# A change to a kernel

A Trainium2 kernel in raw Bass. Each change is traced through the code before it is run; then its result is given, and at the end why.

## The inputs

From the reference program:

~~~python
kernel_name = 'mk_cond_resid_d4_seqx_r4_a2c222'
~~~

The reference program's inputs, by name, type and shape:

~~~text
x: float32 [8, 512, 256]
cond_1024: float32 [8, 256]
L0_cond_W1: float32 [256, 256]
L0_cond_b1: float32 [256]
L0_cond_W2: float32 [256, 256]
L0_cond_b2: float32 [256]
L1_cond_router_W: float32 [512, 8]
L1_cond_router_bias: float32 [8]
L1_cond_w1: float32 [256, 512]
L1_cond_w3: float32 [256, 512]
L1_cond_w2: float32 [512, 256]
L1_cond_W1e: float32 [8, 256, 256]
L1_cond_W2e: float32 [8, 256, 256]
L2_cond_Wx: float32 [256, 1024]
L2_cond_Wh: float32 [256, 1024]
L2_cond_b: float32 [1024]
L3_cond_W: float32 [256, 512]
L3_cond_b: float32 [256]
L3_cond_alpha: float32 [256]
~~~

## The kernel

This version passes the check below. Parts that the changes do not touch are left out, as marked.

~~~python
from contextlib import ExitStack
import numpy as np
import concourse.bass as bass
from concourse import mybir
F32, F16, BF16, U32 = mybir.dt.float32, mybir.dt.float16, mybir.dt.bfloat16, mybir.dt.uint32
ALU = mybir.AluOpType
ACT = mybir.ActivationFunctionType
AX = mybir.AxisListType
B, T, D = 8, 512, 256
P = 128
KD = D // P
STEPS = 16
TOK = STEPS * B
CHUNKS = T // STEPS
PART = STEPS // 2
PTOK = PART * B
PARTS = T // PART
HS, HE, E = 512, 256, 8
HB = KD * B
SCALE = 256.0
SHARED = 2
UNITS = SHARED + E
SUMS = UNITS - 1
ROUTE = 15
LAG = PART + 3
IG_TILES, FO_TILES = (0, 1, 6, 7), (2, 3, 4, 5)
TILES = [("ig", j) for j in range(4)] + [("fo", j) for j in range(4)]
FIRST_UP = STEPS + PART - 1
def base(c):
    return STEPS * c - FIRST_UP
PIECES = {
    -14: [("router",)],
    0: [("up", 0, 0), ("up", 0, 1), ("up", 0, 2), ("up", 0, 3)],
    2: [("up", 1, 0), ("up", 1, 1)],
    3: [("up", 1, 2), ("up", 1, 3), ("up", 2, 0), ("up", 2, 1)],
    4: [("down", 0, 0), ("down", 0, 1)],
    5: [("up", 3, 0), ("up", 3, 1)],
    6: [("down", 1, 0), ("down", 1, 1)],
    7: [("down", 2, 0), ("down", 2, 1), ("up", 4, 0)],
    8: [("up", 4, 1), ("down", 3, 0), ("down", 3, 1)],
    9: [("up", 5, 0), ("up", 5, 1)],
# ... lines 42 to 52 left out
}
for j in range(8):
    PIECES[23 + j] = [("gate", 1, j)]
ORDER = {"gate": 0, "down": 1, "up": 1, "turn": 2, "router": 3}
UP_END = {0: 0, 1: 3, 2: 3, 3: 5, 4: 8, 5: 9, 6: 11, 7: 12, 8: 13, 9: 15}
GLU_AT = (1, 4)
HID_HI_AT, HID_AT = (2, 5), (3, 5)
SUM_EARLY_AT = {2: 8, 3: 9, 4: 11, 5: 12, 6: 14, 8: 16, 9: 18}
SUM_LATE_AT = {1: 7, 7: 15}
HID_LO_AT = {0: 3, 1: 5, 2: 5, 3: 6, 4: 9, 5: 10, 6: 12, 7: 13, 8: 14, 9: 16}
X1_AT, X1_SPLIT_AT, LOGITS_AT, POW_AT, ROUTING_AT = -16, -15, -13, -8, -7
X2_AT = 19
Z_AFTER, SCAN_INPUTS_AFTER, Y_AFTER = PART, PART + 2, LAG + PART
BEGIN, END = base(0) + X1_AT, T + Y_AFTER
def live(s):
    return [(c, s - base(c)) for c in range(CHUNKS) if X1_AT <= s - base(c) <= 30]
def part_at(s, after):
    p, more = divmod(s - after, PART)
    return p if more == 0 and 0 <= p < PARTS else None
def wait(eng, sem, count):
    if count > 0:
        eng.wait_ge(sem, count)
def build(nc, x, cond, vec_cols, L0_W1, L0_W2, router_W, router_b, w1, w3, w2, W1e, W2e,
          Wx, Wh, bias_rows, L3_W, out):
    with ExitStack() as ctx:
        def sb(name, shape, dt=F32):
            return ctx.enter_context(nc.sbuf_tensor(name, shape, dt))
        def pb(name, shape):
            return ctx.enter_context(nc.psum_tensor(name, shape, F32))
        def sem(name):
            return ctx.enter_context(nc.semaphore(name))
        def pair(name, shape):
            return sb(name + "_hi", shape, F16), sb(name + "_lo", shape, F16)
# ... lines 86 to 88 left out
        NB = 5 * KD
# ... lines 90 to 94 left out
        routerW = sb("routerW", [P, 2 * KD, E])
# ... lines 96 to 107 left out
        router_p = pair("router", [P, KD, E])
# ... lines 109 to 127 left out
        x1T = sb("x1T", [P, 3, KD, TOK])
        x2T = sb("x2T", [P, 2, KD, TOK])
        x1_p, x2_p = pair("x1", [P, 2, KD, TOK]), pair("x2", [P, KD, TOK])
# ... lines 131 to 133 left out
        hid = sb("hid", [P, 3, 2 * TOK])
        hid_p = pair("hid", [P, 3, 2 * TOK])
# ... lines 136 to 150 left out
        denom_eps = sb("denom_eps", [P, 1])
        recip = sb("recip", [P, 1])
# ... lines 153 to 174 left out
        tok_ps = pb("tok_ps", [P, 512])
        scan_ps = pb("scan_ps", [P, KD, PTOK])
        w_cond, w_gate, w_vecs, w_bias = sem("w_cond"), sem("w_gate"), sem("w_vecs"), sem("w_bias")
        w_router = sem("w_router")
# ... lines 179 to 192 left out
        x2_ready, x2_high, x2_low = sem("x2_ready"), sem("x2_high"), sem("x2_low")
        router_done, logits_ready, exp_ready = sem("router_done"), sem("logits_ready"), sem("exp_ready")
        route = sem("route")
        up_done = sem("up_done")
        tanh_ready, glu_half, glu_done = sem("tanh_ready"), sem("glu_half"), sem("glu_done")
        gelu_done, hid_ready = sem("gelu_done"), sem("hid_ready")
# ... lines 199 to 209 left out
        y_ready = sem("y_ready")
        G = 3 * D
        every = slice(None)
        SPLITS = [("router", router_p, every, every, routerW[:, 0:KD], SCALE, (w_router, 16), -39)]
        for q in range(SHARED):
            cols, tiles = slice(2 * P * q, 2 * P * (q + 1)), slice(2 * q, 2 * (q + 1))
            SPLITS += [(f"w1_{q}", w1_p, every, cols, w1_sb, SCALE, (w_glu, 32), -38 + q),
                       (f"w3_{q}", w3_p, every, cols, w3_sb, SCALE, (w_glu, 32), -38 + q),
                       (f"w2_{q}", w2_p, tiles, every, w2_sb, SCALE, (w_glu_down, 16), (-21, -19)[q])]
        UP_SPLIT_AT = (0, 2, 4, 6, 7, 9, 10, 11)
        DOWN_SPLIT_AT = (5, 6, 8, 9, 10, 12, 13, 15)
# ... lines 221 to 225 left out
        for gate in range(4):
# ... lines 227 to 232 left out
        SPLITS.sort(key=lambda split: split[-1])
        def split_count(name):
            return [split[0] for split in SPLITS].index(name) + 1
        def splits_at(s):
            for n, (_, (hi, lo), mid, cols, src, factor, arrival, when) in enumerate(SPLITS):
                if when == s:
                    yield n + 1, src[:, mid, cols], hi[:, mid, cols], lo[:, mid, cols], factor, arrival
        def hid_free(eng, c, q):
            wait(eng, down_done, UNITS * c + q - 2)
        block = ctx.enter_context(nc.Block())
        @block.sync
        def _(sp):
            def load(dst, src, s):
                sp.dma_start(dst, src).then_inc(s, 16)
            def load_x(c):
                wait(sp, x1_ready, c - 1)
                sp.dma_start(x_in[:, c % 2], x[:, :, TOK * c:TOK * (c + 1)]).then_inc(x_here[c % 2], 16)
            load(gateW1[:, :, :], L0_W1.rearrange("(k p) n -> p k n", p=P), w_gate)
# ... lines 251 to 275 left out
        def _(pool):
# ... lines 277 to 288 left out
            pool.tensor_tensor(h_both[:, 0, :, 1, :], cond2[:, :, :], h_both[:, 0, :, 0, :], ALU.subtract)\
                .then_inc(lo_ready, 1)
            pool.tensor_tensor(s_lo[:, 0], condT[:, :, :], s_hi[:, 0], ALU.subtract).then_inc(s_lo_ready, 1)
            pool.tensor_tensor(leaked[:, :, :], condT[:, :, :], leak[:, :, :], ALU.mult).then_inc(leaked_ready, 1)
            def split_biases():
                links = [0]
                def link(ins):
                    links[0] += 1
                    ins.then_inc(bias_chain, 1)
                    pool.wait_ge(bias_chain, links[0])
# ... lines 299 to 311 left out
            for s in range(BEGIN, END + 1):
# ... lines 313 to 315 left out
                for c, v in live(s):
                    if v == X1_SPLIT_AT:
                        pool.wait_ge(x1_high, c + 1)
                        pool.tensor_tensor(x1_p[1][:, c % 2], x1T[:, c % 3], x1_p[0][:, c % 2], ALU.subtract)\
                            .then_inc(x1_low, 1)
                    if v == X2_AT:
                        pool.wait_ge(x2_high, c + 1)
                        pool.tensor_tensor(x2_p[1][:, :, :], x2T[:, c % 2], x2_p[0][:, :, :], ALU.subtract)\
                            .then_inc(x2_low, 1)
                p = part_at(s, Z_AFTER)
                if p is not None:
                    pool.wait_ge(z_ready, p + 1)
                    pool.tensor_tensor(z_p[1][:, :, :], z[:, p % 2].rearrange("p k t b -> p k (t b)"),
                                       z_p[0][:, :, :], ALU.subtract).then_inc(z_split, 1)
                for c, v in live(s):
                    for q in range(UNITS):
                        if v == HID_LO_AT[q]:
                            r = (UNITS * c + q) % 3
                            if q < SHARED:
                                pool.wait_ge(glu_done, SHARED * c + q + 1)
                            else:
                                pool.wait_ge(gelu_done, E * c + q - SHARED + 1)
                            pool.tensor_tensor(hid_p[1][:, r], hid[:, r], hid_p[0][:, r], ALU.subtract)\
                                .then_inc(hid_ready, 1)
                p = part_at(s, Y_AFTER)
                if p is not None:
                    wait(pool, y_stored[p % 2], 16 * (p // 2))
                    pool.wait_ge(s_hist_ready, PART * (p + 1))
                    pool.tensor_tensor(y[:, p % 2].rearrange("p k t b -> p (k t b)"),
                                       z[:, p % 2].rearrange("p k t b -> p (k t b)"),
# ... lines 346 to 352 left out
                if 0 <= scan < T - 1:
                    was = s_hist[:, scan // PART % 2, :, scan % PART, :]
                    pool.wait_ge(s_hist_ready, scan + 1)
                    pool.tensor_tensor(s_lo[:, (scan + 1) % 2], was, s_hi[:, (scan + 1) % 2], ALU.subtract)\
                        .then_inc(s_lo_ready, 1)
                    pool.tensor_tensor(leaked[:, :, :], was, leak[:, :, :], ALU.mult).then_inc(leaked_ready, 1)
        @block.scalar
        def _(act):
            def load(dst, src, s):
                act.dma_start(dst, src).then_inc(s, 16)
            load(condT[:, :, :], cond.rearrange("(k p) b -> p k b", p=P), w_cond)
            load(vecs[:, :, :], vec_cols, w_vecs)
# ... lines 365 to 367 left out
            def split_high(s):
                for _, src, hi, _, factor, arrival in splits_at(s):
                    act.wait_ge(*arrival)
                    act.activation(hi, src, ACT.Copy, scale=factor).then_inc(w_high, 1)
            act.wait_ge(consts, CONSTS)
            act.activation(table_in[:, :], cell_gates[:, 0, 3 * HB:3 * HB + 1], ACT.Gelu)
            for n in range(2):
                act.wait_ge(gate_pre, KD * (n + 1))
                act.activation(sig[:, n], pre[:, n], ACT.Tanh, scale=0.5).then_inc(gate_tanh_ready, 1)
            for s in range(BEGIN, END + 1):
                split_high(s)
                scan = s - LAG
                for c, v in live(s):
                    if v == X1_SPLIT_AT:
                        act.wait_ge(x1_ready, c + 1)
                        act.activation(x1_p[0][:, c % 2], x1T[:, c % 3], ACT.Copy).then_inc(x1_high, 1)
                    for q in range(SHARED):
                        if v == UP_END[q] + 1:
                            act.wait_ge(up_done, UNITS * c + q + 1)
                            act.activation(gate_tanh[:, q, :], up_ps[q][:, 0:2, :].rearrange("p a n -> p (a n)"),
                                           ACT.Tanh, scale=0.5 / SCALE).then_inc(tanh_ready, 1)
                    for q in range(SHARED, UNITS):
                        if v == UP_END[q] + 1:
                            r, sums = (UNITS * c + q) % 3, up_ps[q % 2][:, 0:2, :].rearrange("p a n -> p (a n)")
                            act.wait_ge(up_done, UNITS * c + q + 1)
                            hid_free(act, c, q)
                            act.activation(hid_p[0][:, r], sums, ACT.Gelu, scale=1.0 / SCALE)
                            act.activation(hid[:, r], sums, ACT.Gelu, scale=1.0 / SCALE).then_inc(gelu_done, 1)
                    if v == X2_AT:
                        act.wait_ge(x2_ready, c + 1)
                        wait(act, inputs_done, c)
                        act.activation(x2_p[0][:, :, :], x2T[:, c % 2], ACT.Copy).then_inc(x2_high, 1)
                if 0 <= s < T:
                    now, then = cell_gates[:, s % 2], cell_gates[:, (s + 1) % 2]
                    act.wait_ge(ig_summed, s + 1)
                    act.activation(now[:, 0:3 * HB], gate_sums[:, s % 2, 0:3 * HB], ACT.Tanh, scale=0.5 / SCALE)\
                       .then_inc(igf_act, 1)
                if 0 <= scan < T:
                    act.wait_ge(s_done, scan + 1)
                    act.activation(s_gate[:, :, :],
                                   scan_ps[:, :, scan % PART * B:(scan % PART + 1) * B], ACT.Tanh,
                                   scale=0.5 / SCALE).then_inc(s_sig, 1)
                if 0 <= s < T:
                    act.wait_ge(o_summed, s + 1)
                    act.activation(now[:, 4 * HB:5 * HB], gate_sums[:, s % 2, 3 * HB:4 * HB], ACT.Tanh,
                                   scale=0.5 / SCALE)
                    act.wait_ge(cell_done, s + 1)
                    act.activation(tanh_c[:, :], then[:, 3 * HB:4 * HB], ACT.Tanh, scale=0.5).then_inc(tanh_done, 1)
                if 0 <= scan < T:
                    act.wait_ge(s_pre_done, scan + 1)
                    if scan < T - 1:
                        act.activation(s_hi[:, (scan + 1) % 2], s_pre[:, :, :], ACT.Tanh).then_inc(s_hi_ready, 1)
                    act.activation(s_hist[:, scan // PART % 2, :, scan % PART, :], s_pre[:, :, :], ACT.Tanh)\
                       .then_inc(s_hist_ready, 1)
        @block.vector
        def _(dve):
            links = [0]
            def link(ins):
                links[0] += 1
                ins.then_inc(chain, 1)
                dve.wait_ge(chain, links[0])
            def split_low(s):
                for count, src, hi, lo, factor, arrival in splits_at(s):
                    dve.wait_ge(*arrival)
                    dve.wait_ge(w_high, count)
                    dve.scalar_tensor_tensor(out=lo, in0=src, scalar=factor, in1=hi, op0=ALU.mult,
                                             op1=ALU.subtract).then_inc(w_low, 1)
# ... lines 435 to 451 left out
            for n in range(2):
                dve.wait_ge(gate_ps_ready, n + 1)
                for o in range(KD):
                    dve.tensor_scalar(pre[:, n, o], tok_ps[:, HB * n + B * o:HB * n + B * (o + 1)],
                                      (1.0, 0.5)[n], vecs[:, n, o:o + 1], ALU.mult, ALU.add).then_inc(gate_pre, 1)
                dve.wait_ge(gate_tanh_ready, n + 1)
                if n == 0:
                    dve.wait_ge(gate_pre, KD)
                    dve.scalar_tensor_tensor(out=hid_gate[:, :, :], in0=sig[:, 0], scalar=1.0, in1=pre[:, 0],
                                             op0=ALU.add, op1=ALU.mult).then_inc(gate_hid, 1)
                    dve.wait_ge(cond_ps_ready, 1)
                    dve.tensor_copy(cond_logits[:, :], up_ps[1][:, 0, 0:E])
# ... lines 464 to 466 left out
            def routing(c, u):
                def after(n):
                    dve.wait_ge(route, ROUTE * c + n)
                if u == 0:
                    dve.wait_ge(exp_ready, c + 1)
                    dve.tensor_scalar(exp_plus[:, :], exp_neg[:, :], 1.0, None, ALU.add).then_inc(route, 1)
                    after(1)
                    dve.reciprocal(scores[:, :], exp_plus[:, :]).then_inc(route, 1)
                if u == 1:
                    after(2)
                    dve.tensor_tensor(biased[:, :], scores[:, :], router_bias[:, :], ALU.add).then_inc(route, 1)
                    after(3)
                    dve.tensor_copy(took_wait[:, :], biased[:, 0:1])
                    dve.max(out=best[:, :], in_=biased[:, :]).then_inc(route, 1)
                if u == 2:
                    after(4)
                    dve.tensor_copy(took_wait[:, :], best[:, 0:1])
                    dve.max_index(best_at[:, :], best[:, :], biased[:, :]).then_inc(route, 1)
                    after(5)
                    dve.tensor_copy(best_atf[:, :], best_at[:, 0:2]).then_inc(route, 1)
                if u == 3:
                    after(6)
                    dve.tensor_scalar(is_first[:, :], expert_row[:, :], best_atf[:, 0:1], None,
                                      ALU.is_equal).then_inc(route, 1)
                    after(7)
                    dve.scalar_tensor_tensor(out=chosen[:, :], in0=expert_row[:, :], scalar=best_atf[:, 1:2],
                                             in1=is_first[:, :], op0=ALU.is_equal, op1=ALU.add).then_inc(route, 1)
                if u == 4:
                    after(8)
                    dve.scalar_tensor_tensor(out=chosen_scores[:, :], in0=scores[:, :], scalar=1.0,
                                             in1=chosen[:, :], op0=ALU.mult, op1=ALU.mult,
                                             accum_out=denom[:, :]).then_inc(route, 1)
                if u == 5:
                    after(9)
                    dve.tensor_scalar(denom_eps[:, :], denom[:, :], 1e-9, None, ALU.add).then_inc(route, 1)
                    dve.tensor_scalar(even[:, :], denom[:, :], 1e-9, 0.5, ALU.is_le, ALU.mult).then_inc(route, 1)
                if u == 6:
                    after(11)
                    dve.reciprocal(recip[:, :], denom_eps[:, :]).then_inc(route, 1)
                    dve.tensor_scalar(evened[:, :], chosen[:, :], even[:, 0:1], None, ALU.mult).then_inc(route, 1)
                if u == 7:
                    after(13)
                    dve.scalar_tensor_tensor(out=norm[:, :], in0=denom[:, :], scalar=1e-9, in1=recip[:, :],
                                             op0=ALU.is_gt, op1=ALU.mult).then_inc(route, 1)
                    after(14)
                    dve.scalar_tensor_tensor(out=combine[:, c % 2, :], in0=chosen_scores[:, :],
                                             scalar=norm[:, 0:1], in1=evened[:, :], op0=ALU.mult, op1=ALU.add)\
                       .then_inc(route, 1)
            def sum_unit(c, q):
                dve.wait_ge(down_done, UNITS * c + q + 1)
                got = tok_ps[:, 0:D]
                if q == 1:
                    ins = dve.tensor_copy(moe_sum[:, :], got)
                else:
                    if q == SHARED:
                        dve.wait_ge(route, ROUTE * (c + 1))
                    dve.wait_ge(sum_done, SUMS * c + q - 1)
                    ins = dve.scalar_tensor_tensor(out=moe_sum[:, :], in0=got,
                                                   scalar=combine[:, c % 2, q - SHARED:q - SHARED + 1],
                                                   in1=moe_sum[:, :], op0=ALU.mult, op1=ALU.add)
                ins.then_inc(sum_done, 1)
            def glu(c, q):
                dve.wait_ge(tanh_ready, SHARED * c + q + 1)
                dve.scalar_tensor_tensor(out=glu_tmp[:, q, :], in0=gate_tanh[:, q, :], scalar=1.0,
                                         in1=up_ps[q][:, 0:2, :].rearrange("p a n -> p (a n)"),
                                         op0=ALU.add, op1=ALU.mult).then_inc(glu_half, 1)
            def glu_hid(c, q, to):
                if to is hid_p[0]:
                    dve.wait_ge(glu_half, SHARED * c + q + 1)
                    hid_free(dve, c, q)
                return dve.scalar_tensor_tensor(out=to[:, (UNITS * c + q) % 3], in0=glu_tmp[:, q, :],
                                                scalar=0.5 / SCALE ** 2,
                                                in1=up_ps[q][:, 2:4, :].rearrange("p a n -> p (a n)"),
                                                op0=ALU.mult, op1=ALU.mult)
            def early(s):
                split_low(s)
                p = part_at(s, Z_AFTER)
                if p is not None:
                    c, half = p // 2, p % 2
                    dve.wait_ge(h2_ready, PART * (p + 1))
                    dve.wait_ge(x2_ready, c + 1)
                    wait(dve, scan_in_done, p)
                    wait(dve, y_ready, p - 1)
                    for to in (z_p[0][:, :, :], z[:, p % 2].rearrange("p k t b -> p k (t b)")):
                        ins = dve.scalar_tensor_tensor(
                            out=to, in0=h2[:, p % 2].rearrange("p k t b -> p k (t b)"), scalar=0.5,
                            in1=x2T[:, c % 2, :, PTOK * half:PTOK * (half + 1)], op0=ALU.mult, op1=ALU.add)
                    ins.then_inc(z_ready, 1)
                for c, v in live(s):
                    if v == X2_AT:
                        dve.wait_ge(sum_turned, c + 1)
                        dve.wait_ge(router_done, min(c + 3, CHUNKS))
                        dve.scalar_tensor_tensor(out=x2T[:, c % 2].rearrange("p k n -> p (k n)"),
                                                 in0=tok_ps[:, D:2 * D], scalar=1.0 / (3.0 * SCALE),
                                                 in1=x1T[:, c % 3].rearrange("p k n -> p (k n)"),
                                                 op0=ALU.mult, op1=ALU.add).then_inc(x2_ready, 1)
                    for q in SUM_EARLY_AT:
                        if v == SUM_EARLY_AT[q]:
                            sum_unit(c, q)
                    if v == HID_HI_AT[1]:
                        glu_hid(c, 1, hid_p[0])
            def late(s):
                for c, v in live(s):
                    for q in SUM_LATE_AT:
                        if v == SUM_LATE_AT[q]:
                            sum_unit(c, q)
                    if v == HID_HI_AT[0]:
                        glu_hid(c, 0, hid_p[0])
                    for q in range(SHARED):
                        if v == HID_AT[q]:
                            glu_hid(c, q, hid).then_inc(glu_done, 1)
                        if v == GLU_AT[q]:
                            glu(c, q)
                    if v == X1_AT:
                        dve.wait_ge(x_here[c % 2], 16 * (c // 2 + 1))
                        if c == 0:
                            dve.wait_ge(two_ready, 1)
                        dve.tensor_tensor(x1T[:, c % 3].rearrange("p k (t b) -> p k t b", b=B),
                                          x_in[:, c % 2].rearrange("p k (t b) -> p k t b", b=B),
                                          two_plus_gate[:, :, :].unsqueeze(2).broadcast_to([P, KD, STEPS, B]),
                                          ALU.mult).then_inc(x1_ready, 1)
            def route_step(s):
                for c, v in live(s):
                    if v == LOGITS_AT:
                        dve.wait_ge(router_done, c + 1)
                        dve.scalar_tensor_tensor(out=neg_logits[:, :], in0=tok_ps[:, 0:E], scalar=-1.0 / SCALE,
                                                 in1=cond_logits[:, :], op0=ALU.mult, op1=ALU.subtract)\
                           .then_inc(logits_ready, 1)
                    if ROUTING_AT <= v < ROUTING_AT + 8:
                        routing(c, v - ROUTING_AT)
            def summed(to, ps, tiles, s):
                at = s % PART * B
                return dve.tensor_reduce(gate_sums[:, s % 2, to].rearrange("p (j b) -> p j b", b=B),
                                         ps[:, :, tiles, at:at + B].rearrange("p a j b -> p j b a"), AX.X, ALU.add)
            for s in range(BEGIN, END + 1):
                scan = s - LAG
                early(s)
                if 0 <= s < T:
                    half = s // PART % 2
                    now, then = cell_gates[:, s % 2], cell_gates[:, (s + 1) % 2]
                    dve.wait_ge(f_done, s + 1)
                    summed(slice(2 * HB, 3 * HB), fo_ps[half], slice(0, 2), s).then_inc(f_summed, 1)
                    dve.wait_ge(ig_done, s + 1)
                    summed(slice(0, 2 * HB), ig_ps[half], slice(0, 4), s).then_inc(ig_summed, 1)
                late(s)
                if 0 <= s < T:
# ... lines 613 to 617 left out
                    dve.wait_ge(o_done, s + 1)
                    summed(slice(3 * HB, 4 * HB), fo_ps[half], slice(2, 4), s).then_inc(o_summed, 1)
                    dve.wait_ge(parts_done, s + 1)
                    dve.scalar_tensor_tensor(out=then[:, 3 * HB:4 * HB], in0=parts[:, 1], scalar=0.5,
                                             in1=parts[:, 0], op0=ALU.mult, op1=ALU.add).then_inc(cell_done, 1)
                route_step(s)
                if 0 <= scan < T:
                    dve.wait_ge(s_sig, scan + 1)
                    dve.scalar_tensor_tensor(out=gated[:, :, :], in0=s_gate[:, :, :], scalar=1.0,
                                             in1=z[:, scan // PART % 2, :, scan % PART, :], op0=ALU.add,
                                             op1=ALU.mult).then_inc(s_gated, 1)
                    dve.wait_ge(s_gated, scan + 1)
                    dve.wait_ge(leaked_ready, scan + 1)
                    dve.scalar_tensor_tensor(out=s_pre[:, :, :], in0=gated[:, :, :], scalar=0.5,
                                             in1=leaked[:, :, :], op0=ALU.mult, op1=ALU.add).then_inc(s_pre_done, 1)
                if 0 <= s < T:
                    o = now[:, 4 * HB:5 * HB].rearrange("p (k b) -> p k b", b=B)
# ... lines 635 to 637 left out
                    if s < T - 1:
                        dve.scalar_tensor_tensor(out=h_both[:, (s + 1) % 2, :, 0, :], in0=o, scalar=1.0, in1=tc,
                                                 op0=ALU.add, op1=ALU.mult).then_inc(hi_ready, 1)
                    dve.scalar_tensor_tensor(out=h_now, in0=o, scalar=1.0, in1=tc, op0=ALU.add, op1=ALU.mult)\
                       .then_inc(h2_ready, 1)
                    if s < T - 1:
                        dve.wait_ge(h2_ready, s + 1)
                        dve.tensor_tensor(h_both[:, (s + 1) % 2, :, 1, :], h_now, h_both[:, (s + 1) % 2, :, 0, :],
                                          ALU.subtract).then_inc(lo_ready, 1)
        @block.tensor
        def _(pe):
            mm = pe.matmul
            pe.wait_ge(cond_tok_ready, KD)
            pe.wait_ge(w_router, 16)
            for k in range(KD):
                ins = mm(up_ps[1][:, 0, 0:E], cond_tok[:, k].rearrange("p t b -> p (t b)"), routerW[:, KD + k, :],
# ... lines 654 to 656 left out
            for n, w, src in ((0, gateW1, condT), (1, gateW2, hid_gate)):
# ... lines 658 to 664 left out
                ins.then_inc(gate_ps_ready, 1)
            def add(to, w, a, start=False):
                return mm(to, w, a, start=start, stop=True, skip_group_check=True)
            def add_split(to, W, a, start=False):
                add(to, W[0], a[0], start=start)
                add(to, W[1], a[0])
                return add(to, W[0], a[1])
            def gate_tile(c, half, n):
                which, j = TILES[n]
                ps, tile = (ig_ps, IG_TILES[j]) if which == "ig" else (fo_ps, FO_TILES[j])
                toks, cols = slice(PTOK * half, PTOK * (half + 1)), slice(P * tile, P * (tile + 1))
                to = ps[half][:, 0, j, :]
                if half == 0 and n == 0:
                    if c == 0:
                        pe.wait_ge(bias_chain, BIAS_STEPS)
                        pe.wait_ge(pick_tok_ready, 1)
                        pe.wait_ge(w_low, split_count("Wx_3"))
                    pe.wait_ge(x2_low, c + 1)
                add(to, bias_parts[:, :], pick_tok[:, tile], start=(j == 0))
                for k in range(KD):
                    ins = add_split(to, [w[:, k, cols] for w in Wx_p], [a[:, k, toks] for a in x2_p])
                if half == 1 and n == len(TILES) - 1:
                    ins.then_inc(inputs_done, 1)
            def scan_inputs(p):
                if p == 0:
                    pe.wait_ge(w_low, len(SPLITS))
                pe.wait_ge(z_split, p + 1)
                wait(pe, s_sig, PART * p)
                for o in range(KD):
                    add(scan_ps[:, o, :], bias_parts[:, :], pick_tok[:, 4 * KD + o], start=(o == 0))
                    for k in range(KD):
                        ins = add_split(scan_ps[:, o, :], [w[:, KD + k, P * o:P * (o + 1)] for w in leak_p],
                                        [a[:, k] for a in z_p])
                ins.then_inc(scan_in_done, 1)
            def up(c, q, part):
                ps = up_ps[q % 2]
                if part == 0:
                    if q == 0:
                        pe.wait_ge(x1_low, c + 1)
                        wait(pe, gelu_done, E * c - 1)
                    elif q == 1:
                        wait(pe, gelu_done, E * c)
                    elif q < 2 * SHARED:
                        pe.wait_ge(glu_done, SHARED * c + q - 1)
                    else:
                        pe.wait_ge(gelu_done, E * c + q - 3)
                if c == 0 and part % 2 == 0:
                    pe.wait_ge(w_low, split_count(f"w{1 if part == 0 else 3}_{q}" if q < SHARED
                                                  else f"W1e_{q - SHARED}"))
                for k in range(KD):
                    if q < SHARED:
                        at = 2 * P * q + P * (part % 2)
                        W = [w[:, k, at:at + P] for w in (w1_p, w3_p)[part // 2]]
                    else:
                        W = [w[:, KD * (q - SHARED) + k, P * part:P * (part + 1)] for w in W1e_p]
# ... lines 720 to 722 left out
            def down(c, q, part):
                if part == 0:
                    pe.wait_ge(hid_ready, UNITS * c + q + 1)
                    if q == 0:
                        wait(pe, x2_ready, c)
                        pe.wait_ge(logits_ready, min(c + 2, CHUNKS))
                    elif q >= SHARED:
                        pe.wait_ge(sum_done, SUMS * c + q - 1)
                    if c == 0:
                        pe.wait_ge(w_low, split_count(f"w2_{q}" if q < SHARED else f"W2e_{q - SHARED}"))
                W = [w[:, 2 * q + part, :] for w in w2_p] if q < SHARED else \
                    [w[:, 2 * (q - SHARED) + part, :] for w in W2e_p]
                ins = add_split(tok_ps[:, 0:D], [h[:, (UNITS * c + q) % 3, TOK * part:TOK * (part + 1)] for h in hid_p],
                                W, start=(part == 0 and q != 1))
                if part == 1:
                    ins.then_inc(down_done, 1)
            def turn(c):
                pe.wait_ge(sum_done, SUMS * (c + 1))
                for h in range(KD):
                    ins = pe.transpose(tok_ps[:, D + P * h:D + P * (h + 1)], moe_sum[:, P * h:P * (h + 1)], ident[:, :])
                ins.then_inc(sum_turned, 1)
            def router(c):
                pe.wait_ge(x1_low, c + 1)
                if c == 0:
                    pe.wait_ge(w_low, split_count("router"))
                    pe.wait_ge(two_ready, 1)
                for h in range(KD):
                    for x_part, w_part in ((0, 0), (0, 1), (1, 0)):
                        ins = add(tok_ps[:, 0:E], x1_p[x_part][:, c % 2, h], router_p[w_part][:, h],
                                  start=(h == 0 and x_part == w_part))
                ins.then_inc(router_done, 1)
# ... lines 754 to 775 left out
                    def low_weights(ps, j, tile):
                        for k in range(KD):
                            add(ps[half][:, 0, j, at:at + B], Wh_p[1][:, k, P * tile:P * (tile + 1)], h[:, k, 0, :])
                    def high_weights(ps, j, tile):
                        for k in range(KD):
                            ins = add(ps[half][:, :, j, at:at + B], Wh_p[0][:, k, P * tile:P * (tile + 1)], h[:, k])
                        return ins
# ... lines 783 to 815 left out
CONSTS = 6
CH_STATE = 3
BIAS_STEPS = 10
def kernel(**inputs):
    import concourse.bacc as bacc
    from concourse.bass_utils import run_bass_kernel_spmd
    def rows(a):
        return np.ascontiguousarray(np.asarray(a))
# ... lines 824 to 848 left out
    for name, a in laid:
        a = rows(a)
        arrays[name + "_dram"] = a
        args.append(nc.dram_tensor(name + "_dram", a.shape, mybir.dt.from_np(a.dtype), kind="ExternalInput").ap())
    out = nc.dram_tensor("out_dram", (P, KD, T * B), F32, kind="ExternalOutput").ap()
# ... lines 854 to 857 left out
~~~

## The check

Each version is built for the chip and then run in the instruction-level simulator with its race detector on. The run must end, and the outputs must be finite and agree with the reference within bounds. A version can fail by a data race, a semaphore race, a deadlock, NaN or inf, wrong values, a read of memory that it has not written, or a refusal by the build. The simulator fills memory that was never written with NaN and refuses most reads of bytes that still belong to an earlier tile.

## Change 1, to the kernel above

~~~diff
--- before.py
+++ after.py
@@ -32,10 +32,10 @@
     -14: [("router",)],
     0: [("up", 0, 0), ("up", 0, 1), ("up", 0, 2), ("up", 0, 3)],
     2: [("up", 1, 0), ("up", 1, 1)],
-    3: [("up", 1, 2), ("up", 1, 3), ("up", 2, 0), ("up", 2, 1)],
-    4: [("down", 0, 0), ("down", 0, 1)],
-    5: [("up", 3, 0), ("up", 3, 1)],
-    6: [("down", 1, 0), ("down", 1, 1)],
+    3: [("up", 1, 2), ("up", 1, 3), ("up", 2, 0)],
+    4: [("up", 2, 1), ("down", 0, 0)],
+    5: [("down", 0, 1), ("up", 3, 0)],
+    6: [("up", 3, 1), ("down", 1, 0), ("down", 1, 1)],
     7: [("down", 2, 0), ("down", 2, 1), ("up", 4, 0)],
     8: [("up", 4, 1), ("down", 3, 0), ("down", 3, 1)],
     9: [("up", 5, 0), ("up", 5, 1)],
@@ -53,17 +53,19 @@
 }
 for j in range(8):
     PIECES[23 + j] = [("gate", 1, j)]
-ORDER = {"gate": 0, "down": 1, "up": 1, "turn": 2, "router": 3}
-UP_END = {0: 0, 1: 3, 2: 3, 3: 5, 4: 8, 5: 9, 6: 11, 7: 12, 8: 13, 9: 15}
-GLU_AT = (1, 4)
-HID_HI_AT, HID_AT = (2, 5), (3, 5)
+ORDER = {"gate": 0, "up": 1, "down": 2, "turn": 3, "router": 4}
+UP_END = {0: 0, 1: 3, 2: 4, 3: 6, 4: 8, 5: 9, 6: 11, 7: 12, 8: 13, 9: 15}
+GLU_LATE_AT = (1, 4)
+HID_HI_LATE_AT = (2, 5)
+HID_EARLY_AT, HID_LATE_AT = {1: 5}, {0: 3}
 SUM_EARLY_AT = {2: 8, 3: 9, 4: 11, 5: 12, 6: 14, 8: 16, 9: 18}
 SUM_LATE_AT = {1: 7, 7: 15}
-HID_LO_AT = {0: 3, 1: 5, 2: 5, 3: 6, 4: 9, 5: 10, 6: 12, 7: 13, 8: 14, 9: 16}
-X1_AT, X1_SPLIT_AT, LOGITS_AT, POW_AT, ROUTING_AT = -16, -15, -13, -8, -7
-X2_AT = 19
-Z_AFTER, SCAN_INPUTS_AFTER, Y_AFTER = PART, PART + 2, LAG + PART
-BEGIN, END = base(0) + X1_AT, T + Y_AFTER
+HID_LO_EARLY_AT = {0: 4, 1: 6}
+HID_LO_LATE_AT = {2: 6, 3: 8, 4: 9, 5: 10, 6: 12, 7: 13, 8: 14, 9: 16}
+X1_AT, X1_SPLIT_AT, LOGITS_AT, POW_AT, ROUTING_AT = -15, -14, -13, -10, -9
+X2_AT, X2_LOW_AT = 19, (19, 20)
+Z_AFTER, SCAN_INPUTS_AFTER, LAST_AFTER, Y_AFTER = PART, PART + 2, LAG + PART - 1, LAG + PART + 3
+BEGIN, END = base(0) + X1_AT, T - PART + Y_AFTER
 def live(s):
     return [(c, s - base(c)) for c in range(CHUNKS) if X1_AT <= s - base(c) <= 30]
 def part_at(s, after):
@@ -318,25 +320,17 @@
                         pool.wait_ge(x1_high, c + 1)
                         pool.tensor_tensor(x1_p[1][:, c % 2], x1T[:, c % 3], x1_p[0][:, c % 2], ALU.subtract)\
                             .then_inc(x1_low, 1)
-                    if v == X2_AT:
-                        pool.wait_ge(x2_high, c + 1)
-                        pool.tensor_tensor(x2_p[1][:, :, :], x2T[:, c % 2], x2_p[0][:, :, :], ALU.subtract)\
-                            .then_inc(x2_low, 1)
+                    for half in range(2):
+                        if v == X2_LOW_AT[half]:
+                            toks = slice(PTOK * half, PTOK * (half + 1))
+                            pool.wait_ge(x2_high, 2 * c + half + 1)
+                            pool.tensor_tensor(x2_p[1][:, :, toks], x2T[:, c % 2, :, toks], x2_p[0][:, :, toks],
+                                               ALU.subtract).then_inc(x2_low, 1)
                 p = part_at(s, Z_AFTER)
                 if p is not None:
                     pool.wait_ge(z_ready, p + 1)
                     pool.tensor_tensor(z_p[1][:, :, :], z[:, p % 2].rearrange("p k t b -> p k (t b)"),
                                        z_p[0][:, :, :], ALU.subtract).then_inc(z_split, 1)
-                for c, v in live(s):
-                    for q in range(UNITS):
-                        if v == HID_LO_AT[q]:
-                            r = (UNITS * c + q) % 3
-                            if q < SHARED:
-                                pool.wait_ge(glu_done, SHARED * c + q + 1)
-                            else:
-                                pool.wait_ge(gelu_done, E * c + q - SHARED + 1)
-                            pool.tensor_tensor(hid_p[1][:, r], hid[:, r], hid_p[0][:, r], ALU.subtract)\
-                                .then_inc(hid_ready, 1)
                 p = part_at(s, Y_AFTER)
                 if p is not None:
                     wait(pool, y_stored[p % 2], 16 * (p // 2))
@@ -394,9 +388,11 @@
                             act.activation(hid_p[0][:, r], sums, ACT.Gelu, scale=1.0 / SCALE)
                             act.activation(hid[:, r], sums, ACT.Gelu, scale=1.0 / SCALE).then_inc(gelu_done, 1)
                     if v == X2_AT:
-                        act.wait_ge(x2_ready, c + 1)
                         wait(act, inputs_done, c)
-                        act.activation(x2_p[0][:, :, :], x2T[:, c % 2], ACT.Copy).then_inc(x2_high, 1)
+                        for half in range(2):
+                            toks = slice(PTOK * half, PTOK * (half + 1))
+                            act.wait_ge(x2_ready, 2 * c + half + 1)
+                            act.activation(x2_p[0][:, :, toks], x2T[:, c % 2, :, toks], ACT.Copy).then_inc(x2_high, 1)
                 if 0 <= s < T:
                     now, then = cell_gates[:, s % 2], cell_gates[:, (s + 1) % 2]
                     act.wait_ge(ig_summed, s + 1)
@@ -470,44 +466,52 @@
                 if u == 0:
                     dve.wait_ge(exp_ready, c + 1)
                     dve.tensor_scalar(exp_plus[:, :], exp_neg[:, :], 1.0, None, ALU.add).then_inc(route, 1)
+                if u == 1:
                     after(1)
                     dve.reciprocal(scores[:, :], exp_plus[:, :]).then_inc(route, 1)
-                if u == 1:
+                if u == 2:
                     after(2)
                     dve.tensor_tensor(biased[:, :], scores[:, :], router_bias[:, :], ALU.add).then_inc(route, 1)
+                if u == 3:
                     after(3)
                     dve.tensor_copy(took_wait[:, :], biased[:, 0:1])
                     dve.max(out=best[:, :], in_=biased[:, :]).then_inc(route, 1)
-                if u == 2:
+                if u == 4:
                     after(4)
                     dve.tensor_copy(took_wait[:, :], best[:, 0:1])
                     dve.max_index(best_at[:, :], best[:, :], biased[:, :]).then_inc(route, 1)
+                if u == 5:
                     after(5)
                     dve.tensor_copy(best_atf[:, :], best_at[:, 0:2]).then_inc(route, 1)
-                if u == 3:
+                if u == 6:
                     after(6)
                     dve.tensor_scalar(is_first[:, :], expert_row[:, :], best_atf[:, 0:1], None,
                                       ALU.is_equal).then_inc(route, 1)
+                if u == 7:
                     after(7)
                     dve.scalar_tensor_tensor(out=chosen[:, :], in0=expert_row[:, :], scalar=best_atf[:, 1:2],
                                              in1=is_first[:, :], op0=ALU.is_equal, op1=ALU.add).then_inc(route, 1)
-                if u == 4:
+                if u == 8:
                     after(8)
                     dve.scalar_tensor_tensor(out=chosen_scores[:, :], in0=scores[:, :], scalar=1.0,
                                              in1=chosen[:, :], op0=ALU.mult, op1=ALU.mult,
                                              accum_out=denom[:, :]).then_inc(route, 1)
-                if u == 5:
+                if u == 9:
                     after(9)
                     dve.tensor_scalar(denom_eps[:, :], denom[:, :], 1e-9, None, ALU.add).then_inc(route, 1)
+                if u == 10:
                     dve.tensor_scalar(even[:, :], denom[:, :], 1e-9, 0.5, ALU.is_le, ALU.mult).then_inc(route, 1)
-                if u == 6:
+                if u == 11:
+                    after(10)
+                    dve.reciprocal(recip[:, :], denom_eps[:, :]).then_inc(route, 1)
+                if u == 12:
                     after(11)
-                    dve.reciprocal(recip[:, :], denom_eps[:, :]).then_inc(route, 1)
                     dve.tensor_scalar(evened[:, :], chosen[:, :], even[:, 0:1], None, ALU.mult).then_inc(route, 1)
-                if u == 7:
-                    after(13)
+                if u == 13:
+                    after(12)
                     dve.scalar_tensor_tensor(out=norm[:, :], in0=denom[:, :], scalar=1e-9, in1=recip[:, :],
                                              op0=ALU.is_gt, op1=ALU.mult).then_inc(route, 1)
+                if u == 14:
                     after(14)
                     dve.scalar_tensor_tensor(out=combine[:, c % 2, :], in0=chosen_scores[:, :],
                                              scalar=norm[:, 0:1], in1=evened[:, :], op0=ALU.mult, op1=ALU.add)\
@@ -531,20 +535,26 @@
                                          in1=up_ps[q][:, 0:2, :].rearrange("p a n -> p (a n)"),
                                          op0=ALU.add, op1=ALU.mult).then_inc(glu_half, 1)
             def glu_hid(c, q, to):
-                if to is hid_p[0]:
-                    dve.wait_ge(glu_half, SHARED * c + q + 1)
-                    hid_free(dve, c, q)
+                dve.wait_ge(glu_half, SHARED * c + q + 1)
+                hid_free(dve, c, q)
                 return dve.scalar_tensor_tensor(out=to[:, (UNITS * c + q) % 3], in0=glu_tmp[:, q, :],
                                                 scalar=0.5 / SCALE ** 2,
                                                 in1=up_ps[q][:, 2:4, :].rearrange("p a n -> p (a n)"),
                                                 op0=ALU.mult, op1=ALU.mult)
+            def hid_low(c, q):
+                r = (UNITS * c + q) % 3
+                if q < SHARED:
+                    dve.wait_ge(glu_done, 2 * (SHARED * c + q + 1))
+                else:
+                    dve.wait_ge(gelu_done, E * c + q - SHARED + 1)
+                dve.tensor_tensor(hid_p[1][:, r], hid[:, r], hid_p[0][:, r], ALU.subtract).then_inc(hid_ready, 1)
             def early(s):
                 split_low(s)
                 p = part_at(s, Z_AFTER)
                 if p is not None:
                     c, half = p // 2, p % 2
                     dve.wait_ge(h2_ready, PART * (p + 1))
-                    dve.wait_ge(x2_ready, c + 1)
+                    dve.wait_ge(x2_ready, 2 * c + half + 1)
                     wait(dve, scan_in_done, p)
                     wait(dve, y_ready, p - 1)
                     for to in (z_p[0][:, :, :], z[:, p % 2].rearrange("p k t b -> p k (t b)")):
@@ -556,27 +566,15 @@
                     if v == X2_AT:
                         dve.wait_ge(sum_turned, c + 1)
                         dve.wait_ge(router_done, min(c + 3, CHUNKS))
-                        dve.scalar_tensor_tensor(out=x2T[:, c % 2].rearrange("p k n -> p (k n)"),
-                                                 in0=tok_ps[:, D:2 * D], scalar=1.0 / (3.0 * SCALE),
-                                                 in1=x1T[:, c % 3].rearrange("p k n -> p (k n)"),
-                                                 op0=ALU.mult, op1=ALU.add).then_inc(x2_ready, 1)
+                        sums = tok_ps[:, D:2 * D].rearrange("p (k n) -> p k n", k=KD)
+                        for half in range(2):
+                            toks = slice(PTOK * half, PTOK * (half + 1))
+                            dve.scalar_tensor_tensor(out=x2T[:, c % 2, :, toks], in0=sums[:, :, toks],
+                                                     scalar=1.0 / (3.0 * SCALE), in1=x1T[:, c % 3, :, toks],
+                                                     op0=ALU.mult, op1=ALU.add).then_inc(x2_ready, 1)
                     for q in SUM_EARLY_AT:
                         if v == SUM_EARLY_AT[q]:
                             sum_unit(c, q)
-                    if v == HID_HI_AT[1]:
-                        glu_hid(c, 1, hid_p[0])
-            def late(s):
-                for c, v in live(s):
-                    for q in SUM_LATE_AT:
-                        if v == SUM_LATE_AT[q]:
-                            sum_unit(c, q)
-                    if v == HID_HI_AT[0]:
-                        glu_hid(c, 0, hid_p[0])
-                    for q in range(SHARED):
-                        if v == HID_AT[q]:
-                            glu_hid(c, q, hid).then_inc(glu_done, 1)
-                        if v == GLU_AT[q]:
-                            glu(c, q)
                     if v == X1_AT:
                         dve.wait_ge(x_here[c % 2], 16 * (c // 2 + 1))
                         if c == 0:
@@ -585,6 +583,28 @@
                                           x_in[:, c % 2].rearrange("p k (t b) -> p k t b", b=B),
                                           two_plus_gate[:, :, :].unsqueeze(2).broadcast_to([P, KD, STEPS, B]),
                                           ALU.mult).then_inc(x1_ready, 1)
+                    for q in HID_EARLY_AT:
+                        if v == HID_EARLY_AT[q]:
+                            glu_hid(c, q, hid).then_inc(glu_done, 1)
+                    for q in HID_LO_EARLY_AT:
+                        if v == HID_LO_EARLY_AT[q]:
+                            hid_low(c, q)
+            def late(s):
+                for c, v in live(s):
+                    for q in SUM_LATE_AT:
+                        if v == SUM_LATE_AT[q]:
+                            sum_unit(c, q)
+                    for q in range(SHARED):
+                        if v == HID_HI_LATE_AT[q]:
+                            glu_hid(c, q, hid_p[0]).then_inc(glu_done, 1)
+                        if v == GLU_LATE_AT[q]:
+                            glu(c, q)
+                    for q in HID_LATE_AT:
+                        if v == HID_LATE_AT[q]:
+                            glu_hid(c, q, hid).then_inc(glu_done, 1)
+                    for q in HID_LO_LATE_AT:
+                        if v == HID_LO_LATE_AT[q]:
+                            hid_low(c, q)
             def route_step(s):
                 for c, v in live(s):
                     if v == LOGITS_AT:
@@ -592,7 +612,7 @@
                         dve.scalar_tensor_tensor(out=neg_logits[:, :], in0=tok_ps[:, 0:E], scalar=-1.0 / SCALE,
                                                  in1=cond_logits[:, :], op0=ALU.mult, op1=ALU.subtract)\
                            .then_inc(logits_ready, 1)
-                    if ROUTING_AT <= v < ROUTING_AT + 8:
+                    if ROUTING_AT <= v < ROUTING_AT + ROUTE:
                         routing(c, v - ROUTING_AT)
             def summed(to, ps, tiles, s):
                 at = s % PART * B
@@ -620,12 +640,13 @@
                     dve.wait_ge(parts_done, s + 1)
                     dve.scalar_tensor_tensor(out=then[:, 3 * HB:4 * HB], in0=parts[:, 1], scalar=0.5,
                                              in1=parts[:, 0], op0=ALU.mult, op1=ALU.add).then_inc(cell_done, 1)
-                route_step(s)
                 if 0 <= scan < T:
                     dve.wait_ge(s_sig, scan + 1)
                     dve.scalar_tensor_tensor(out=gated[:, :, :], in0=s_gate[:, :, :], scalar=1.0,
                                              in1=z[:, scan // PART % 2, :, scan % PART, :], op0=ALU.add,
                                              op1=ALU.mult).then_inc(s_gated, 1)
+                route_step(s)
+                if 0 <= scan < T:
                     dve.wait_ge(s_gated, scan + 1)
                     dve.wait_ge(leaked_ready, scan + 1)
                     dve.scalar_tensor_tensor(out=s_pre[:, :, :], in0=gated[:, :, :], scalar=0.5,
@@ -674,12 +695,12 @@
                 ps, tile = (ig_ps, IG_TILES[j]) if which == "ig" else (fo_ps, FO_TILES[j])
                 toks, cols = slice(PTOK * half, PTOK * (half + 1)), slice(P * tile, P * (tile + 1))
                 to = ps[half][:, 0, j, :]
-                if half == 0 and n == 0:
-                    if c == 0:
+                if n == 0:
+                    if c == 0 and half == 0:
                         pe.wait_ge(bias_chain, BIAS_STEPS)
                         pe.wait_ge(pick_tok_ready, 1)
                         pe.wait_ge(w_low, split_count("Wx_3"))
-                    pe.wait_ge(x2_low, c + 1)
+                    pe.wait_ge(x2_low, 2 * c + half + 1)
                 add(to, bias_parts[:, :], pick_tok[:, tile], start=(j == 0))
                 for k in range(KD):
                     ins = add_split(to, [w[:, k, cols] for w in Wx_p], [a[:, k, toks] for a in x2_p])
@@ -705,7 +726,7 @@
                     elif q == 1:
                         wait(pe, gelu_done, E * c)
                     elif q < 2 * SHARED:
-                        pe.wait_ge(glu_done, SHARED * c + q - 1)
+                        pe.wait_ge(glu_done, 2 * (SHARED * c + q - 1))
                     else:
                         pe.wait_ge(gelu_done, E * c + q - 3)
                 if c == 0 and part % 2 == 0:
@@ -724,7 +745,7 @@
                 if part == 0:
                     pe.wait_ge(hid_ready, UNITS * c + q + 1)
                     if q == 0:
-                        wait(pe, x2_ready, c)
+                        wait(pe, x2_ready, 2 * c)
                         pe.wait_ge(logits_ready, min(c + 2, CHUNKS))
                     elif q >= SHARED:
                         pe.wait_ge(sum_done, SUMS * c + q - 1)
~~~

### Trace

1. Hunks in order.
- `PIECES` 3 to 6: moves `("up",2,1)`, `("down",0,0/1)`, `("up",3,0/1)` by a step; touches `up_ps`, `tok_ps`.
- Constants: `ORDER`, `UP_END`, the hid and glu step tables, `X1_AT` -16 to -15, `X1_SPLIT_AT` -15 to -14, `POW_AT` and `ROUTING_AT` earlier by 2, `X2_LOW_AT`, `LAST_AFTER`, `Y_AFTER`, `BEGIN`, `END`.
- Pool: x2 low part in two halves (`x2_high`, `x2_low`); the hid low part removed.
- ACT: x2 high part in halves (`x2_ready`, `x2_high`).
- DVE `routing`: 8 sub-steps become 15 (`route`).
- DVE `glu_hid`, new `hid_low` (`glu_done`, `hid_ready`), z wait on `x2_ready`, x2 in halves, x1 moved to `early`, `late` rebuilt, `route_step` moved after `gated`.
- PE: `gate_tile`, `up`, `down` waits rescaled.

2. Routing counts. The increments in order are exp_plus 1, scores 2, biased 3, best 4, best_at 5, best_atf 6, is_first 7, chosen 8, chosen_scores 9, denom_eps 10, even 11, recip 12, evened 13, norm 14, combine 15. `recip` has `after(10)`, `evened` has `after(11)`, `norm` has `after(12)`, and `combine` has `after(14)`, which covers 13. Fifteen equals `ROUTE`. The window is v = -9..5, and the first reader of `combine` is unit 2 at v = 8, with `dve.wait_ge(route, ROUTE * (c + 1))`. The next chunk starts at this chunk's v = 7, after combine at v = 5. It closes.

3. `glu_done` now counts two per shared unit. For q = 0 the high part is late at v = 2 and hid late at v = 3. For q = 1 hid is early at v = 5 and the high part late at v = 5. `hid_low` runs at v = 4 and v = 6 with thresholds 2(2c+1) and 2(2c+2), so both parts are present. For q = 1, can hid at early v = 5 precede its input? `glu` is late at v = 4 and `glu_hid` waits on `glu_half`, so no. `up` q = 2 waits for 2(2c+1), meaning both reads of `up_ps[0]`. At step 3 PE waits on DVE's late part, which needs only `f_done` and `ig_done` of that step, before `o_done`. The order of pieces against these matmuls is in PE's step loop, partly left out; no cycle shows in the printed lines.

4. `hid_ready` is now on DVE. The removed Pool block held the waits on `glu_done` and `gelu_done`; `hid_low` holds both. Order of increments: q = 0 at 4, 1 at early 6, 2 at late 6, 3 at 8, 4 at 9, up to 9 at 16, so counts match unit order. For q = 2 ACT's Gelu is at v = 5 (`UP_END` 4); for q = 3, at v = 7. Slot reuse is covered by `hid_free`: q = 3 waits for `down_done` 10c+1, the end of unit 0, whose down ends at step 5. No fault.

5. x2 in halves. DVE increments `x2_ready` twice per chunk; ACT waits for 2c+half+1, Pool for `x2_high` 2c+half+1, PE for `x2_low` 2c+half+1. Pool's second half runs at v = 20; the printed half-1 gate pieces begin at 23. `down` waits for 2c, that is both halves of the preceding chunk. All operands are SBUF except the DVE's single PSUM input `sums`, which is legal. It closes.

6. Output tail. `Y_AFTER` = 11 + 8 + 3 = 22 and `END` = 512 - 8 + 22 = 526; part 63 is taken at 8·63 + 22 = 526, inside the loop. The last scan, 511, is at s = 522. Does `s_hist` get overwritten early? y of part p is at 8p+22, z of p+2 waits for `y_ready` p+1 at 8p+24, and the scan overwrite is at 8p+27, after that wait. `LAST_AFTER` has no printed reader.

7. Start of the loop. `FIRST_UP` = 16 + 8 - 1 = 23, so `base(0)` = -23. Before, `BEGIN` = -23 - 16 = -39. After, `BEGIN, END = base(0) + X1_AT, ...` gives -38. Does anything happen at -39? `SPLITS = [("router", router_p, ..., (w_router, 16), -39)]`. `splits_at` yields an entry only `if when == s`, and ACT calls `split_high(s)` only within `for s in range(BEGIN, END + 1)`. The first s is -38, which selects `w1_0` and `w3_0`. The router entry is never selected on ACT. ACT's printed code before its loop has no other write of `router_p`; the DVE setup is partly left out, but the printed `split_low` is called from `early(s)`, in the same range. The diff does not alter -39.

8. Consequence for the counts. ACT's first `w_high` increments at -38 bring it to 2. DVE's `dve.wait_ge(w_high, count)` uses list positions: `w1_0` has 2, `w3_0` has 3. The third comes from ACT's `split_high(-37)`, ahead of ACT's wait for `x1_ready`, so DVE passes step -38 and produces x1. At -37, `w1_1` has 4, which is met, and `w3_1` has 5, which needs a later split. The last entry would wait for `len(SPLITS)` while ACT makes at most `len(SPLITS) - 1` increments. That wait never ends, so a hang stands at the end of the weight splits at the latest.

9. Consequence for the data, and which comes first. PE `router(0)` is at -23 - 14 = -37. It waits for `x1_low` 1: DVE's x1 at -38, ACT's copy at -37, then Pool's subtract at -37. It waits for `w_low` >= `split_count("router")` = 1, which the `w1_0` split now supplies, and for `two_ready`. Both can be met without the missing split. It then reads `router_p[w_part][:, h]`, both parts of which nothing has written. This read takes place ahead of any final standstill. The unwritten bytes are NaN in the simulator.

10. Remaining start points. The split of `x1` at -14 and the router at -14 share a step, but ACT and Pool do their part at the head of the step, and the router carries `pe.wait_ge(x1_low, c + 1)`. `turn` precedes `router` in `ORDER` as before. `load_x` waits on `x1_ready` only. No further fault.

11. Weighing. The lost router split is certain on every schedule, as it follows from fixed loop bounds. It has two effects: a matmul on never-written `router_p`, and a `w_high` count that falls one short. The matmul is reached first, since its waits are satisfied early and a hang is reported only once nothing can progress. The forecast is a read of unwritten memory; a hang is the second possibility if the read itself is not reported, and NaN the third.

Verdict before the run: it reads memory that it has not written, or goes out of bounds (chance of passing: 3 in 100).

### Result

The version read memory that it had not written, or went out of bounds.

~~~text
RuntimeError: Attempt to read data for sbuf tensor router_hi (id: 38) accessed memory that's uninitialized
~~~

## Trying a fix

Step 7 found it, and step 9 named this read: `router_hi` is `router_p[0]`, whose split is set at -39 while `BEGIN` is now -38. The loops must reach -39. Moving `BEGIN` alone restores every split there and keeps the new `X1_AT`.

~~~diff
--- before.py
+++ after.py
@@ -66,5 +66,5 @@
 X2_AT, X2_LOW_AT = 19, (19, 20)
 Z_AFTER, SCAN_INPUTS_AFTER, LAST_AFTER, Y_AFTER = PART, PART + 2, LAG + PART - 1, LAG + PART + 3
-BEGIN, END = base(0) + X1_AT, T - PART + Y_AFTER
+BEGIN, END = base(0) + X1_AT - 1, T - PART + Y_AFTER
 def live(s):
     return [(c, s - base(c)) for c in range(CHUNKS) if X1_AT <= s - base(c) <= 30]
~~~

`BEGIN` becomes -39, so ACT and DVE both select the router split and `w_high` and `w_low` again match the list positions. `live(-39)` is empty, so the printed loops add no other work. The remaining risk is a fault that the early stop hid: the waits of the moved pieces, the low parts now made on DVE, or a left-out loop that depends on `BEGIN`. The printed counts close, which favours a pass. Chance of passing: 83 in 100.

The patched version passed the check.

The pass confirms that the start of the loop was the fault, and no second one shows in the simulator; the patched version was not run on a chip. The patch cures it: the split at -39 is made again. It gives up the later `BEGIN` of -38, so the loops keep one step whose `live` list is empty. Another place to mend is the -39 of the `"router"` entry, set to `BEGIN`.

## Why change 1 failed

A split runs only if its step equals an `s` of the loop, as the test `when == s` in `splits_at` shows. Before the change the entry at -39 was selected because the loop began at -39; nothing in the printed code ties the two numbers together.

PE's wait in `router(0)` gives no protection. It asks for a count of 1, not for a named split, so the first `w_low` increment of any split meets it.

A chip would be harmed too, by the code: the router would multiply by bytes that the kernel never wrote, and `w_high` could rise to one below `len(SPLITS)` at most, so DVE's last split could never pass its wait (not run).

The trace in hindsight. Step 7 decided it, and step 9 carried it to the read of `router_p`. Step 1 is wrong in one detail: in the diff only `("up", 2, 1)`, `("down", 0, 1)` and `("up", 3, 1)` move by a step, while `("down", 0, 0)` stays at 4 and `("up", 3, 0)` at 5; the verdict does not rest on it. The result bears out the forecast of step 11: the unwritten read is reported, neither the hang nor NaN. The hang of step 8 has the same cause; it was not run, and the patched version lacks it because the entry is selected again. Step 8's positions rest on partly left-out `SPLITS` lines, and step 3 leaves the piece order to left-out lines of PE's step loop; the patched version shows no failure there in the simulator.

To carry over. When a change moves a schedule's first step, compare the new loop bound with every literal step in the work lists, since an entry matched by equality below the bound is silently dropped. Where waits count list positions, check whether a later entry's increment can satisfy the wait meant for the dropped one.
